# A change to a kernel

A Trainium2 kernel in raw Bass. Each change is traced through the code before it is run; then its result is given, and at the end why.

## The inputs

From the reference program:

~~~python
kernel_name = 'mk_decoder_preln_d1_seqx_r4_b667c4'
~~~

The reference program's inputs, by name, type and shape:

~~~text
x: float32 [4, 512, 256]
ctx_1024: float32 [4, 1601, 256]
L0_attn_Wz_f: float32 [256, 256]
L0_attn_bz_f: float32 [256]
L0_attn_Wh_f: float32 [256, 256]
L0_attn_bh_f: float32 [256]
L0_attn_Wz_b: float32 [256, 256]
L0_attn_bz_b: float32 [256]
L0_attn_Wh_b: float32 [256, 256]
L0_attn_bh_b: float32 [256]
L0_attn_W_out: float32 [512, 256]
L0_attn_b_out: float32 [256]
L0_xattn_Wq: float32 [256, 256]
L0_xattn_Wk: float32 [256, 256]
L0_xattn_Wv: float32 [256, 256]
L0_ffn_Wq: float32 [256, 512]
L0_ffn_bq: float32 [512]
L0_ffn_bn_gamma: float32 [64]
L0_ffn_bn_beta: float32 [64]
L0_ffn_sub_key0: float32 [32, 32]
L0_ffn_sub_key1: float32 [32, 32]
L0_ffn_expert_down: float32 [256, 256]
L0_ffn_expert_up: float32 [256, 256]
~~~

## The kernel

This version passes the check below. Parts that the changes do not touch are left out, as marked.

~~~python
import concourse.bass as bass
from concourse import mybir
from contextlib import ExitStack
F32 = mybir.dt.float32
F32R = mybir.dt.float32r
ALU = mybir.AluOpType
ACT = mybir.ActivationFunctionType
AX = mybir.AxisListType
P = 128
BATCH, SEQ, D = 4, 512, 256
TOKENS = BATCH * SEQ
TPB = SEQ // P
TILES = TOKENS // P
DC = D // P
CTX = 1601
CT = -(-CTX // P)
CLAST = CTX - (CT - 1) * P
CPAD = CTX + CTX % 2
PIECES = DC * -(-CTX // SEQ) + (CT - 1) // 2 + 1
RAW = 4
LN_EPS = BN_EPS = 1e-5
NORM_EPS = 1e-12
HEADS, QD = 8, 64
HALF = QD // 2
KEYS, TOPK, EXPERTS = 32, 4, 256
QC = HEADS * QD // P
ATT_SCALE = float(D) ** -0.5
class Stage:
    def __init__(self, nc, ctx, name):
        self.nc, self.ctx, self.name = nc, ctx, name
    def sb(self, name, shape, dt=F32):
        return self.ctx.enter_context(self.nc.sbuf_tensor(f"{self.name}_{name}", shape, dt))
    def ps(self, name, shape, dt=F32):
        return self.ctx.enter_context(self.nc.psum_tensor(f"{self.name}_{name}", shape, dt))
    def sem(self, name):
        return self.ctx.enter_context(self.nc.semaphore(f"{self.name}_{name}"))
# ... lines 37 to 51 left out
def split_products(pe, out, pairs):
    n = len(pairs)
    for i, ((lh, ll), (rh, rl)) in enumerate(pairs):
        pe.matmul(out, lh, rh, start=(i == 0), stop=False)
        pe.matmul(out, lh, rl, start=False, stop=False)
        last = pe.matmul(out, ll, rh, start=False, stop=(i == n - 1))
    return last
def rstd_head(dve, link, var, ve):
    link(dve.tensor_scalar(ve, var, LN_EPS, None, ALU.add))
def rstd_tail(dve, link, ve, root, y, t, u, rstd):
    link(dve.reciprocal(y, root))
    link(dve.tensor_tensor(t, y, y, ALU.mult))
    link(dve.scalar_tensor_tensor(out=u, in0=t, scalar=-0.5, in1=ve, op0=ALU.mult, op1=ALU.mult))
    return dve.scalar_tensor_tensor(out=rstd, in0=u, scalar=1.5, in1=y, op0=ALU.add, op1=ALU.mult)
def stage_gru(nc, keep, d):
    x_all, ident, mv2 = keep["x"], keep["ident"], keep["mv2"]
    Mh, Ml, WvTh, WvTl = keep["Mh"], keep["Ml"], keep["WvTh"], keep["WvTl"]
    q0h, q0l = keep["qT0"]
    with ExitStack() as ctx:
        st = Stage(nc, ctx, "gru")
# ... lines 72 to 81 left out
        mv1 = st.sb("mv1", [P, TILES, 2])
        stats2 = st.sb("stats2", [P, TILES, 6])
        ve, root, y0, t0, u0, rstd = (st.sb(n, [P, TILES]) for n in ("ve", "root", "y0", "t0", "u0", "rstd"))
        xn = st.sb("xn", [P, 2, TPB, D])
        xTh = st.sb("xTh", [P, 2, DC, SEQ], F32R)
        xTl = st.sb("xTl", [P, 2, DC, SEQ], F32R)
        z, c, sg, r, g = (st.sb(n, [P, 2, SEQ]) for n in ("z", "c", "sg", "r", "g"))
        hT = st.sb("hT", [P, 2, 2 * DC, SEQ])
        pT = st.ps("pT", [P, DC, SEQ])
        pP = st.ps("pP", [P, 4, SEQ])
        pO = st.ps("pO", [P, 2, 2, D])
        GATES = ("Wz_f", "Wh_f", "Wz_b", "Wh_b")
        def last_bank(t):
            return pO[:, t, 0] if t < 2 else pT[:, t - 2, 0:D]
        ld_x = [st.sem(f"ld_x{b}") for b in range(BATCH)]
        ld_w = [st.sem(f"ld_{n}") for n in GATES]
        ld_wa, ld_small, ld_wout = (st.sem(n) for n in ("ld_wa", "ld_small", "ld_wout"))
        dve_chain, ident_set, ident_ready = st.sem("dve_chain"), st.sem("ident_set"), st.sem("ident_ready")
        ve_ready, root_ready, nbias_ready = st.sem("ve_ready"), st.sem("root_ready"), st.sem("nbias_ready")
        wh_ready, wl_pool, wl_dve = st.sem("wh_ready"), st.sem("wl_pool"), st.sem("wl_dve")
        prep_mm, prep_hi, prep_lo = st.sem("prep_mm"), st.sem("prep_hi"), st.sem("prep_lo")
        xn_ready, xT_mm, xTh_ready, xTl_ready = (st.sem(n) for n in ("xn_ready", "xT_mm", "xTh_ready", "xTl_ready"))
        proj_mm, gates, relu_ready, g_ready, zg_ready, h_ready = (
            st.sem(n) for n in ("proj_mm", "gates", "relu_ready", "g_ready", "zg_ready", "h_ready"))
        ve2_ready, x0_mm, x0_high, x0_low, q0_mm, q0_high = (
            st.sem(n) for n in ("ve2_ready", "x0_mm", "x0_high", "x0_low", "q0_mm", "q0_high"))
        xb_ready, out_mm, x2_ready = st.sem("xb_ready"), st.sem("out_mm"), st.sem("x2_ready")
        ld_piece = [st.sem(f"ld_piece{n}") for n in range(RAW)]
        piece_hi, piece_lo, pad_set = st.sem("piece_hi"), st.sem("piece_lo"), st.sem("pad_set")
        pieces = context_pieces(d, keep, 0)
        FIRST = 6
        UNITS = 2 * DC
        def pieces_at(n):
            left = BATCH * UNITS - FIRST
            return range(PIECES * (n - FIRST) // left, PIECES * (n + 1 - FIRST) // left) if n >= FIRST else range(0)
        with nc.Block() as block:
# ... lines 118 to 134 left out
            def _(pool):
                pool.memset(ident[:], 0.0).then_inc(ident_set, 1)
                pool.wait_ge(ident_set, 1)
                pool.affine_select(out=ident[:], in_=ident[:], compare_op=ALU.not_equal, fill=1.0, base=0,
                                   pattern=[[-1, P]], channel_multiplier=1).then_inc(ident_ready, 1)
                for m in (0, 2):
                    pool.wait_ge(wh_ready, m + 1)
                    pool.tensor_tensor(wl[:, m], w[:, m], wh[:, m].bitcast(F32), ALU.subtract).then_inc(wl_pool, 1)
                for m in (keep["cTh"][0], keep["cTl"][0]):
                    pool.memset(m[:, :, CTX:CPAD].bitcast(F32), 0.0).then_inc(pad_set, 1)
                pool.wait_ge(pad_set, 2)
                pool.wait_ge(ld_small, 32)
                for b in range(BATCH):
                    for u in range(UNITS):
                        n = b * UNITS + u
                        for i in pieces_at(n):
                            pool.wait_ge(piece_hi, i + 1)
                            _, raw, hi, lo = pieces[i]
                            pool.tensor_tensor(lo, raw(i % RAW), hi.bitcast(F32), ALU.subtract).then_inc(piece_lo, 1)
                        pool.wait_ge(gates, 3 * n + 1)
                        pool.wait_ge(g_ready, n + 1)
                        pool.tensor_tensor(z[:, u % 2], z[:, u % 2], g[:, u % 2], ALU.mult).then_inc(zg_ready, 1)
                        if u == 1:
                            pool.wait_ge(xn_ready, b + 1)
                            xb = x_all[:, b * TPB:(b + 1) * TPB, :]
                            pool.tensor_tensor(xb, xb, bout[:].unsqueeze(1).broadcast_to([P, TPB, D]),
                                               ALU.add).then_inc(xb_ready, 1)
            @block.scalar
            def _(act):
                for m in (0, 2):
                    act.dma_start(w[:, m], d[GATES[m]].rearrange("(k p) n -> p k n", p=P)).then_inc(ld_w[m], 16)
                act.dma_start(bias[:], d["gate_bias"]).then_inc(ld_small, 16)
                act.dma_start(bout[:], d["b_out"].partition_broadcast(P)).then_inc(ld_small, 16)
                act.wait_ge(ve_ready, 1)
                act.activation(root[:, 0:TPB], ve[:, 0:TPB], ACT.Sqrt).then_inc(root_ready, 1)
                for m in range(2):
                    act.wait_ge(ld_w[m], 16)
                    act.activation(wh[:, m], w[:, m], ACT.Copy).then_inc(wh_ready, 1)
                def high(b):
                    act.wait_ge(xT_mm, b + 1)
                    if b >= 2:
                        act.wait_ge(proj_mm, 2 * UNITS * (b - 1))
                    for k in range(DC):
                        last = act.activation(xTh[:, b % 2, k], pT[:, k], ACT.Copy)
                    last.then_inc(xTh_ready, 1)
# ... lines 180 to 185 left out
                for b in range(BATCH):
                    for u in range(UNITS):
# ... lines 188 to 196 left out
                        act.activation(z[:, u % 2], zp, ACT.Sigmoid,
                                       bias=bias[:, 2 * way, ch:ch + 1]).then_inc(gates, 1)
                        act.activation(c[:, u % 2], zp, ACT.Sigmoid, scale=-1.0,
                                       bias=nbias[:, 2 * way, ch:ch + 1]).then_inc(gates, 1)
                        act.wait_ge(proj_mm, 2 * n + 2)
                        if n >= 2:
                            act.wait_ge(g_ready, n - 1)
                        act.activation(sg[:, u % 2], pP[:, (2 * n + 1) % 4], ACT.Sigmoid,
                                       bias=bias[:, 2 * way + 1, ch:ch + 1]).then_inc(gates, 1)
                        if n == 0:
                            act.wait_ge(ve_ready, 2)
                            act.activation(root[:, TPB:TILES], ve[:, TPB:TILES], ACT.Sqrt).then_inc(root_ready, 1)
                        if u == 2 and b + 1 < BATCH:
                            high(b + 1)
                        if n == UNITS - 1:
                            act.wait_ge(prep_mm, 1)
                            act.activation(Mh[:], pO[:, 0], ACT.Copy).then_inc(prep_hi, 1)
                            act.wait_ge(ld_wa, 48)
                            act.activation(WvTh[:], wvT[:], ACT.Copy).then_inc(prep_hi, 1)
                act.wait_ge(ve2_ready, 1)
                act.activation(root[:, 0:TPB], ve[:, 0:TPB], ACT.Sqrt).then_inc(root_ready, 1)
                for k in range(DC):
                    act.wait_ge(x0_mm, k + 1)
# ... lines 220 to 224 left out
            def _(dve):
                chained = [0]
                def link(ins):
                    chained[0] += 1
                    ins.then_inc(dve_chain, 1)
                    dve.wait_ge(dve_chain, chained[0])
                def moments(tiles, out, stat):
                    for t in tiles:
                        last = dve.bn_stats(stat[:, t], x_all[:, t])
                    link(last)
                    for t in tiles:
                        last = dve.bn_aggr(out[:, t], stat[:, t])
                    link(last)
                def normalise(b):
                    if b >= 2:
                        dve.wait_ge(xT_mm, b - 1)
                    for t in range(TPB):
                        i = b * TPB + t
                        last = dve.tensor_scalar(xn[:, b % 2, t], x_all[:, i], mv1[:, i, 0:1], rstd[:, i:i + 1],
                                                 ALU.subtract, ALU.mult)
                    last.then_inc(xn_ready, 1)
                def low(b):
                    dve.wait_ge(xTh_ready, b + 1)
                    if b >= 2:
                        dve.wait_ge(proj_mm, 2 * UNITS * (b - 1))
                    for k in range(DC):
                        last = dve.tensor_tensor(xTl[:, b % 2, k], pT[:, k], xTh[:, b % 2, k].bitcast(F32),
                                                 ALU.subtract)
                    last.then_inc(xTl_ready, 1)
                def weight_low(m):
                    dve.wait_ge(wh_ready, m + 1)
                    dve.tensor_tensor(wl[:, m], w[:, m], wh[:, m].bitcast(F32), ALU.subtract).then_inc(wl_dve, 1)
                def variances(n, a, e):
                    for b in range(a // TPB, e // TPB):
                        dve.wait_ge(ld_x[b], 16)
                    moments(range(a, e), mv1, stats)
                    dve.tensor_scalar(ve[:, a:e], mv1[:, a:e, 1], LN_EPS, None, ALU.add).then_inc(ve_ready, 1)
                    dve.wait_ge(ve_ready, n + 1)
                def inverse_roots(n, a, e):
                    dve.wait_ge(root_ready, n + 1)
                    link(rstd_tail(dve, link, ve[:, a:e], root[:, a:e], y0[:, a:e], t0[:, a:e], u0[:, a:e],
                                   rstd[:, a:e]))
                variances(0, 0, TPB)
                inverse_roots(0, 0, TPB)
                normalise(0)
                weight_low(1)
                low(0)
                dve.wait_ge(ld_small, 32)
                dve.tensor_scalar(nbias[:], bias[:], -1.0, None, ALU.mult).then_inc(nbias_ready, 1)
                weight_low(3)
                variances(1, TPB, TILES)
                def scan(b, u):
                    n = b * UNITS + u
                    dve.wait_ge(zg_ready, n + 1)
                    dve.wait_ge(gates, 3 * n + 2)
                    if b >= 2 and u == 0:
                        dve.wait_ge(out_mm, TPB * (b - 1))
                    keepg, add = c[:, u % 2], z[:, u % 2]
                    if u >= DC:
                        keepg, add = c[:, u % 2, ::-1], z[:, u % 2, ::-1]
                    dve.tensor_tensor_scan(hT[:, b % 2, u], keepg, add, 0.0, ALU.mult, ALU.add).then_inc(h_ready, 1)
                def residual(b):
                    dve.wait_ge(xb_ready, b + 1)
                    xb = x_all[:, b * TPB:(b + 1) * TPB, :]
                    if b < BATCH - 1:
                        for n in range(2):
                            dve.wait_ge(out_mm, TPB * b + 2 * (n + 1))
                            last = dve.tensor_tensor(xb[:, 2 * n:2 * n + 2], pO[:, n], xb[:, 2 * n:2 * n + 2], ALU.add)
                    else:
                        for t in range(TPB):
                            dve.wait_ge(out_mm, TPB * b + t + 1)
                            last = dve.tensor_tensor(xb[:, t], last_bank(t), xb[:, t], ALU.add)
                    last.then_inc(x2_ready, 1)
                    dve.wait_ge(x2_ready, b + 1)
                    if b < BATCH - 1:
                        moments(range(b * TPB, (b + 1) * TPB), mv2, stats2)
                for b in range(BATCH):
                    for u in range(UNITS):
# ... lines 303 to 305 left out
                        dve.tensor_scalar(r[:, u % 2], hp, bias[:, 2 * way + 1, ch:ch + 1], 0.0,
                                          ALU.add, ALU.max).then_inc(relu_ready, 1)
                        dve.wait_ge(relu_ready, n + 1)
                        if n >= 2:
                            dve.wait_ge(zg_ready, n - 1)
                        dve.scalar_tensor_tensor(out=g[:, u % 2], in0=sg[:, u % 2], scalar=0.5, in1=r[:, u % 2],
                                                 op0=ALU.min, op1=ALU.add).then_inc(g_ready, 1)
                        if n >= 1:
                            scan((n - 1) // UNITS, (n - 1) % UNITS)
                        if n == 0:
                            inverse_roots(1, TPB, TILES)
                            normalise(1)
                        if u == 1 and b + 2 < BATCH:
                            normalise(b + 2)
                        if u == 2 and b + 1 < BATCH:
                            low(b + 1)
                        if n == UNITS:
                            dve.wait_ge(prep_hi, 1)
                            dve.tensor_tensor(Ml[:], pO[:, 0], Mh[:].bitcast(F32), ALU.subtract).then_inc(prep_lo, 1)
                            dve.wait_ge(prep_hi, 2)
                            dve.tensor_tensor(WvTl[:], wvT[:], WvTh[:].bitcast(F32), ALU.subtract).then_inc(prep_lo, 1)
                        if u == 0 and b >= 2:
                            residual(b - 2)
                            if b == 2:
                                dve.tensor_scalar(ve[:, 0:TPB], mv2[:, 0:TPB, 1], LN_EPS, None, ALU.add)\
                                    .then_inc(ve2_ready, 1)
                    if b == BATCH - 1:
                        residual(b - 1)
                scan(BATCH - 1, UNITS - 1)
                dve.wait_ge(root_ready, 3)
                link(rstd_tail(dve, link, ve[:, 0:TPB], root[:, 0:TPB], y0[:, 0:TPB], t0[:, 0:TPB], u0[:, 0:TPB],
                               rstd[:, 0:TPB]))
                dve.wait_ge(xT_mm, BATCH - 1)
                for t in range(TPB):
                    last = dve.tensor_scalar(xn[:, 0, t], x_all[:, t], mv2[:, t, 0:1], rstd[:, t:t + 1],
                                             ALU.subtract, ALU.mult)
                last.then_inc(xn_ready, 1)
                for k in range(DC):
                    dve.wait_ge(x0_high, k + 1)
                    dve.tensor_tensor(xTl[:, 0, k], pP[:, k], xTh[:, 0, k].bitcast(F32), ALU.subtract).then_inc(x0_low, 1)
                residual(BATCH - 1)
                for k in range(DC):
# ... lines 348 to 350 left out
            def _(pe):
                def attention_weights():
                    pe.wait_ge(ld_wa, 48)
                    for ch in range(DC):
                        for k in range(DC):
                            last = pe.matmul(pO[:, 0, ch], wa[:, 0, k, ch * P:(ch + 1) * P], wa[:, 1, k],
                                             start=(k == 0), stop=(k == DC - 1))
                    last.then_inc(prep_mm, 1)
                def transposes(b):
                    pe.wait_ge(xn_ready, b + 1)
                    if b >= 1:
                        pe.wait_ge(xTl_ready, b)
                    for k in range(DC):
                        for t in range(TPB):
                            last = pe.transpose(pT[:, k, t * P:(t + 1) * P], xn[:, b % 2, t, k * P:(k + 1) * P],
                                                ident[:])
                    last.then_inc(xT_mm, 1)
                def output(b, t):
                    if t == 0:
                        pe.wait_ge(h_ready, UNITS * (b + 1))
                        if b >= 1:
                            pe.wait_ge(x2_ready, b)
                    for k in range(2 * DC):
                        last = pe.matmul(pO[:, t // 2, t % 2], hT[:, b % 2, k, t * P:(t + 1) * P], wout[:, k],
                                         start=(k == 0), stop=(k == 2 * DC - 1))
                    last.then_inc(out_mm, 1)
                def last_output(b):
                    pe.wait_ge(x2_ready, b)
                    for k in range(2 * DC):
                        if k == 2 * DC - 2:
                            pe.wait_ge(xn_ready, BATCH + 1)
                            pe.wait_ge(gates, 3 * BATCH * UNITS)
                            pe.wait_ge(relu_ready, BATCH * UNITS)
                            for c in range(DC):
                                for t in range(TPB):
                                    mm = pe.transpose(pP[:, c, t * P:(t + 1) * P], xn[:, 0, t, c * P:(c + 1) * P],
                                                      ident[:])
                                mm.then_inc(x0_mm, 1)
                        pe.wait_ge(h_ready, UNITS * b + k + 1)
                        for t in range(TPB):
# ... lines 391 to 433 left out
def stage_attention(nc, keep, d):
    x_all, ident, mv2, mv3 = keep["x"], keep["ident"], keep["mv2"], keep["mv3"]
# ... lines 436 to 438 left out
    KB = -(-CPAD // SEQ)
    RING = 3
    GROUPS = [range(i, min(i + 4, CT)) for i in range(0, CT, 4)]
    NG = len(GROUPS)
# ... lines 443 to 462 left out
    SLOTS = [at_tile(g) for g in range(TILES + 2)]
# ... lines 464 to 466 left out
    with ExitStack() as ctx:
        st = Stage(nc, ctx, "att")
        ve, root, y0, t0, u0, rstd = (st.sb(n, [P, TILES]) for n in ("ve", "root", "y0", "t0", "u0", "rstd"))
        xn = st.sb("xn", [P, TPB, D])
# ... lines 471 to 485 left out
        dve_chain, root_ready, ve_ready, xn_ready = (st.sem(n) for n in ("dve_chain", "root_ready", "ve_ready", "xn_ready"))
# ... lines 487 to 494 left out
        def pieces_at(g):
            b, q = g // TPB, -(-PIECES // TPB)
            if b + 1 >= BATCH:
                n = PIECES * (BATCH - 1) + g - TPB * (BATCH - 1)
                return range(n, min(n + 1, len(pieces)))
            return range(b * PIECES + min(q * (g % TPB), PIECES), b * PIECES + min(q * (g % TPB + 1), PIECES))
# ... lines 501 to 513 left out
        def wait_overwrite(eng, it):
            kind, a, i = it
            if kind == "X" and a >= 2:
                eng.wait_ge(bank_full, place[("Q", a - 1, DC - 1)] + 1)
            elif kind == "Q" and a >= 2:
                eng.wait_ge(score_mm, KB * TPB * (a - 1))
            elif kind == "P" and a >= 1:
                eng.wait_ge(value_mm, NG * (a - 1) + i + 1)
            elif kind == "V" and a >= 2:
                eng.wait_ge(bank_full, place[("O", a - 2, 0)] + 1)
        with nc.Block() as block:
            @block.sync
            def _(sp):
                for n, (src, raw, _, _) in enumerate(pieces):
                    if n >= RAW:
                        sp.wait_ge(piece_lo, n - RAW + 1)
                    sp.dma_start(raw(n % RAW), src).then_inc(ld_piece[n % RAW], 16)
            @block.gpsimd
            def _(pool):
                for m in (cTh[1], cTl[1]):
                    pool.memset(m[:, :, CTX:CPAD].bitcast(F32), 0.0).then_inc(pad_set, 1)
                for g in range(TILES):
                    for i in pieces_at(g):
                        pool.wait_ge(piece_hi, i + 1)
                        b = i // PIECES + 1
                        if 2 <= b < BATCH:
                            pool.wait_ge(value_mm, NG * TPB * (b - 1))
                        _, raw, hi, lo = pieces[i]
                        pool.tensor_tensor(lo, raw(i % RAW), hi.bitcast(F32), ALU.subtract).then_inc(piece_lo, 1)
            @block.scalar
            def _(act):
                act.wait_ge(ve_ready, 1)
                act.activation(root[:, TPB:], ve[:, TPB:], ACT.Sqrt).then_inc(root_ready, 1)
                def high(it):
                    n = place[it]
                    act.wait_ge(bank_full, n + 1)
                    wait_overwrite(act, it)
                    to, bank = half(it, 0, n)
                    act.activation(to, bank, ACT.Copy).then_inc(bank_high, 1)
                def values(g):
                    act.wait_ge(value_mm, NG * (g + 1))
                    act.wait_ge(rinv_ready, g + 1)
                    if g >= 2:
                        act.wait_ge(bank_full, place[("V", g - 2, 0)] + 1)
                    act.activation(val[:, g % 2], pA[:, 0:D], ACT.Copy, scale=rinv[:, g % 2:g % 2 + 1])\
                        .then_inc(val_ready, 1)
                for g in range(TILES + 2):
# ... lines 561 to 580 left out
                    if g == TILES - 1:
                        act.wait_ge(ve_ready, 2)
                        act.activation(root[:, 0:TPB], ve[:, 0:TPB], ACT.Sqrt).then_inc(root_ready, 1)
            @block.vector
            def _(dve):
                chained = [0]
                def link(ins):
                    chained[0] += 1
                    ins.then_inc(dve_chain, 1)
                    dve.wait_ge(dve_chain, chained[0])
                def inverse_roots(a, e):
                    return rstd_tail(dve, link, ve[:, a:e], root[:, a:e], y0[:, a:e], t0[:, a:e], u0[:, a:e],
                                     rstd[:, a:e])
                def normalise(b):
                    if b >= 2:
                        dve.wait_ge(bank_full, place[("X", b - 1, DC - 1)] + 1)
                    for t in range(TPB):
                        i = (b % BATCH) * TPB + t
                        mv = mv2 if b < BATCH else mv3
                        last = dve.tensor_scalar(xn[:, t], x_all[:, i], mv[:, i, 0:1], rstd[:, i:i + 1],
                                                 ALU.subtract, ALU.mult)
                    last.then_inc(xn_ready, 1)
                def low(it):
                    n = place[it]
                    dve.wait_ge(bank_high, halved[it] + 1)
                    wait_overwrite(dve, it)
                    to, bank = half(it, 1, n)
                    dve.tensor_tensor(to, bank, half(it, 0, n)[0].bitcast(F32), ALU.subtract).then_inc(bank_free, 1)
                def output(g):
                    n = place[("O", g, 0)]
                    dve.wait_ge(bank_full, n + 1)
                    dve.tensor_tensor(x_all[:, g], pR[:, n % RING, 0:D], x_all[:, g], ALU.add).then_inc(bank_free, 1)
                    dve.wait_ge(bank_free, n + 1)
                    link(dve.bn_stats(stats[:, g], x_all[:, g]))
                    dve.bn_aggr(mv3[:, g], stats[:, g]).then_inc(x3_ready, 1)
                def row_max(g):
                    h = g % 2
                    for j in range(KB):
                        dve.wait_ge(score_mm, KB * g + j + 1)
                        last = dve.tensor_reduce(mx[:, h, j:j + 1], pS[:, j * SEQ:min((j + 1) * SEQ, CTX)], AX.X, ALU.max)
                    link(last)
                    link(dve.tensor_reduce(tmax[:, h:h + 1], mx[:, h], AX.X, ALU.max))
                    dve.tensor_scalar(nmax[:, h:h + 1], tmax[:, h:h + 1], -ATT_SCALE, None, ALU.mult).then_inc(max_ready, 1)
# ... lines 624 to 628 left out
                link(last)
                dve.tensor_scalar(ve[:, TPB:], mv2[:, TPB:, 1], LN_EPS, None, ALU.add).then_inc(ve_ready, 1)
                for g in range(TILES + 2):
                    if 0 <= g - 1 < TILES:
# ... lines 633 to 644 left out
                    if g == 0:
                        dve.wait_ge(root_ready, 1)
                        link(inverse_roots(TPB, TILES))
                    if g % TPB == 0 and g // TPB + 1 < BATCH:
                        normalise(g // TPB + 1)
                    if g == TPB + 1:
                        dve.wait_ge(x3_ready, TPB)
                        dve.tensor_scalar(ve[:, 0:TPB], mv3[:, 0:TPB, 1], LN_EPS, None, ALU.add).then_inc(ve_ready, 1)
                    if g == TILES - 1:
                        dve.wait_ge(root_ready, 2)
                        link(inverse_roots(0, TPB))
                        normalise(BATCH)
            @block.tensor
            def _(pe):
# ... lines 659 to 672 left out
                def item(it):
# ... lines 674 to 691 left out
                    if kind == "X":
                        pe.wait_ge(xn_ready, a)
                        for t in range(TPB):
                            last = pe.transpose(bank[:, t * P:(t + 1) * P], xn[:, t, i * P:(i + 1) * P], ident[:])
# ... lines 696 to 721 left out
def stage_ffn(nc, keep, d):
    x_all, ident, mv3 = keep["x"], keep["ident"], keep["mv3"]
    wqh, wql = keep["wqh"], keep["wql"]
    PER = 2
    GROUPS = TILES // PER
    HALVES = 2 * HEADS
    ROW = KEYS + TOPK
    ABOVE = 8.0
    FIRSTS = EXPERTS // KEYS
    COLS = PER * P
    WEIGH, SUM = 5, 3
    PB = 3
    QS = BATCH * QC
    ES = BATCH * DC
    with ExitStack() as ctx:
        st = Stage(nc, ctx, "ffn")
# ... lines 738 to 747 left out
        ve, root, y0, t0, u0, rstd = (st.sb(n, [P, TILES]) for n in ("ve", "root", "y0", "t0", "u0", "rstd"))
        xn = st.sb("xn", [P, 2, TPB, D])
# ... lines 750 to 780 left out
        def query_bank(n):
            return pO[:, n % 4] if n % 4 < 2 else pS[:, n % 4 - 2]
        def expert_bank(m):
            return pO[:, m % 4] if m % 4 < 2 else pT[:, m % 4 - 2]
        ld_down, ld_small, ld_key, ld_up = st.sem("ld_down"), st.sem("ld_small"), st.sem("ld_key"), st.sem("ld_up")
        zeroed, pair_ready, const_ready, dve_chain = (st.sem(n) for n in ("zeroed", "pair_ready", "const_ready", "dve_chain"))
        ve_ready, root_ready, down_high, down_low = (st.sem(n) for n in ("ve_ready", "root_ready", "down_high", "down_low"))
        keyn_ready, key_mm, key_ready = st.sem("keyn_ready"), st.sem("key_mm"), st.sem("key_ready")
        xn_ready, xT_mm, xTh_ready, xTl_ready = (st.sem(n) for n in ("xn_ready", "xT_mm", "xTh_ready", "xTl_ready"))
# ... lines 790 to 800 left out
        ADD = WEIGH + 2
        POOL_ADDS = TILES - WEIGH
        FIRST_POOL, FIRST_ACT = 2, 4
        LEFT = TILES - WEIGH + 1
        LASTS = TILES - PER
        SHARE = 5
        def wait_query(eng, n, chunks):
            if n < FIRST_POOL:
                eng.wait_ge(q_ready_dve, QC * n + chunks)
            elif n < FIRST_ACT:
                eng.wait_ge(q_ready_pool, QC * (n - FIRST_POOL) + chunks)
            else:
                eng.wait_ge(q_ready_act, QC * (n - FIRST_ACT) + chunks)
        def outer(eng, i, a, b):
            n, t = i // PER, i % PER
            shape = [P, b - a, FIRSTS, KEYS]
            return eng.tensor_tensor(prod[:, i % PB, a:b].rearrange("p h (i j) -> p h i j", j=KEYS),
                                     first[:, n % 2, t, a:b].unsqueeze(3).broadcast_to(shape),
                                     second[:, n % 2, t, a:b].unsqueeze(2).broadcast_to(shape), ALU.mult)
        with nc.Block() as block:
            @block.sync
            def _(sp):
# ... lines 823 to 832 left out
                for i in range(TILES):
                    sp.wait_ge(y_ready, i + 1)
                    sp.dma_start(o[i], x_all[:, i]).then_inc(stored, 16)
                sp.wait_ge(stored, 16 * TILES)
            @block.gpsimd
            def _(pool):
# ... lines 839 to 856 left out
                def add_output(i):
                    pool.wait_ge(out_read, i + 1)
                    pool.tensor_tensor(x_all[:, i], y[:, i % 2], x_all[:, i], ALU.add).then_inc(y_ready, 1)
                for i in range(TILES):
                    n, t = i // PER, i % PER
# ... lines 862 to 878 left out
            def _(act):
                act.wait_ge(ve_ready, 1)
                act.activation(root[:, TPB:], ve[:, TPB:], ACT.Sqrt).then_inc(root_ready, 1)
                def high(b):
                    act.wait_ge(xT_mm, b)
                    for k in range(DC):
                        last = act.activation(xTs[b][0][:, k], pT[:, k], ACT.Copy)
                    last.then_inc(xTh_ready, 1)
                act.wait_ge(ld_small, 32)
                for b in range(BATCH):
# ... lines 889 to 895 left out
                    if b == 0:
                        act.wait_ge(ve_ready, 2)
                        act.activation(kroot[:], k2[:], ACT.Sqrt).then_inc(root_ready, 1)
                        act.wait_ge(ld_down, 16)
                        act.activation(dnh[:], down[:], ACT.Copy).then_inc(down_high, 1)
                act.wait_ge(ve_ready, 3)
                act.activation(broot[:], bve[:], ACT.Sqrt).then_inc(root_ready, 1)
                def normed(n):
                    for c in range(QC):
                        q = qT[:, c, n * COLS:(n + 1) * COLS]
                        act.activation(q, q, ACT.Identity, scale=bn[:, 0:1], bias=bn[:, 1:2])\
                            .then_inc(q_ready_act, 1)
                def squared(n):
                    if n >= 1:
                        act.wait_ge(norm_mm, n)
                    for c in range(QC):
                        wait_query(act, n, c + 1)
                        last = act.activation(sq[:, c], qT[:, c, n * COLS:(n + 1) * COLS], ACT.Square)
                    last.then_inc(sq_ready, 1)
                def norm_root(n):
                    act.wait_ge(n2_ready, n + 1)
                    act.activation(nroot[:, n % 2], n2[:, n % 2], ACT.Sqrt).then_inc(nroot_ready, 1)
                def exponentials(i):
                    n, t = i // PER, i % PER
                    act.wait_ge(s_ready, i + 1)
                    if n >= 2:
                        act.wait_ge(weights_ready, n - 1)
                    act.activation(e[:, n % 2, t], s[:, n % 2, t, :, 0:KEYS], ACT.Exp).then_inc(e_ready, 1)
                def read_output(i):
                    act.wait_ge(out_mm, i + 1)
                    if i >= 2:
                        act.wait_ge(y_ready, i - 1)
                    act.activation(y[:, i % 2], pO[:, i % 2, 0:D], ACT.Copy).then_inc(out_read, 1)
# ... lines 929 to 956 left out
            def _(dve):
                chained = [0]
                def note(ins):
                    ins.then_inc(dve_chain, 1)
                    chained[0] += 1
                    return chained[0]
                def need(count):
                    dve.wait_ge(dve_chain, count)
                def link(ins):
                    need(note(ins))
                def normalise(b):
                    if b >= 3:
                        dve.wait_ge(xT_mm, b - 2)
                    for t in range(TPB):
                        i = b * TPB + t
                        last = dve.tensor_scalar(xn[:, b % 2, t], x_all[:, i], mv3[:, i, 0:1], rstd[:, i:i + 1],
                                                 ALU.subtract, ALU.mult)
                    last.then_inc(xn_ready, 1)
                def low(b):
                    dve.wait_ge(xTh_ready, b)
                    for k in range(DC):
                        last = dve.tensor_tensor(xTs[b][1][:, k], pT[:, k], xTs[b][0][:, k].bitcast(F32), ALU.subtract)
                    last.then_inc(xTl_ready, 1)
                dve.tensor_scalar(ve[:, TPB:], mv3[:, TPB:, 1], LN_EPS, None, ALU.add).then_inc(ve_ready, 1)
                dve.wait_ge(root_ready, 1)
                link(rstd_tail(dve, link, ve[:, TPB:], root[:, TPB:], y0[:, TPB:], t0[:, TPB:], u0[:, TPB:], rstd[:, TPB:]))
                normalise(1)
                dve.wait_ge(ld_key, 64)
                link(dve.tensor_tensor(keysq[:], key[:], key[:], ALU.mult))
                link(dve.tensor_reduce(ku[:], keysq[:], AX.X, ALU.add))
                dve.tensor_scalar(k2[:], ku[:], NORM_EPS ** 2, None, ALU.max).then_inc(ve_ready, 1)
                for b in range(BATCH):
                    for j in range(QC):
# ... lines 990 to 996 left out
                    if b == 0:
                        dve.wait_ge(ve_ready, 2)
                        dve.wait_ge(root_ready, 2)
                        link(rstd_tail(dve, link, k2[:], kroot[:], ky[:], kt[:], ku[:], kinv[:]))
                        dve.tensor_scalar(keyn[:], key[:], kinv[:], None, ALU.mult).then_inc(keyn_ready, 1)
                        dve.wait_ge(down_high, 1)
                        dve.tensor_tensor(dnl[:], down[:], dnh[:].bitcast(F32), ALU.subtract).then_inc(down_low, 1)
                    if b == 1:
                        dve.wait_ge(key_mm, 1)
# ... lines 1006 to 1011 left out
                link(dve.tensor_tensor(diff[:], mv[:, 0:1], pB[:, 0:1], ALU.subtract))
                dve.tensor_scalar(bve[:], diff[:], diff[:], avg[:, 1:2], ALU.mult, ALU.add).then_inc(ve_ready, 1)
                dve.wait_ge(ve_ready, 3)
                dve.wait_ge(root_ready, 3)
                link(rstd_tail(dve, link, bve[:], broot[:], by[:], bt[:], bu[:], brstd[:]))
                link(dve.tensor_tensor(bn[:, 0:1], affine[:, 0:1], brstd[:], ALU.mult))
                dve.tensor_scalar(bn[:, 1:2], bn[:, 0:1], nmean[:], affine[:, 1:2], ALU.mult, ALU.add).then_inc(bn_ready, 1)
                dve.wait_ge(bn_ready, 1)
                def normed(n):
                    for c in range(QC):
                        q = qT[:, c, n * COLS:(n + 1) * COLS]
                        dve.tensor_scalar(q, q, bn[:, 0:1], bn[:, 1:2], ALU.mult, ALU.add).then_inc(q_ready_dve, 1)
                def squares(n):
                    dve.wait_ge(norm_mm, n + 1)
                    dve.tensor_scalar(n2[:, n % 2], pN[:, 0:PER * HALVES], NORM_EPS ** 2, None, ALU.max)\
                        .then_inc(n2_ready, 1)
# ... lines 1028 to 1102 left out
                def shared_products(i):
                    n, t = i // PER, i % PER
                    dve.wait_ge(weights_ready, n + 1)
                    dve.wait_ge(weight_mm, i - PB + 1)
                    a = note(outer(dve, i, 0, 1))
                    outer(dve, i, 1, SHARE)
                    last = prod[:, i % PB, 0, EXPERTS - 1:EXPERTS]
                    need(a)
                    dve.tensor_tensor(last, last, clamped[:, n % 2, t:t + 1], ALU.add).then_inc(prod_done, 1)
                def weigh(i):
                    dve.wait_ge(weight_mm, i + 1)
                    if i >= 2:
                        dve.wait_ge(out_mm, i - 1)
                    dve.tensor_tensor(hT[:, i % 2], pW[:, i % 2, 0:DC * P].rearrange("p (c n) -> p c n", n=P),
                                      gT[:, :, i * P:(i + 1) * P], ALU.mult).then_inc(h_ready, 1)
                def output(i):
                    dve.wait_ge(out_mm, i + 1)
                    dve.wait_ge(y_ready, i)
                    dve.tensor_tensor(x_all[:, i], pO[:, i % 2, 0:D], x_all[:, i], ALU.add).then_inc(y_ready, 1)
                norms_at, picked_at = [], []
                normed(0)
# ... lines 1124 to 1145 left out
            def _(pe):
                def transposes(b):
                    pe.wait_ge(xn_ready, b)
                    if b >= 2:
                        pe.wait_ge(xTl_ready, b - 1)
                    for k in range(DC):
                        for t in range(TPB):
                            last = pe.transpose(pT[:, k, t * P:(t + 1) * P], xn[:, b % 2, t, k * P:(k + 1) * P],
                                                ident[:])
                    last.then_inc(xT_mm, 1)
                def expert_product(m):
                    b, c = m // DC, m % DC
                    if m < 2:
                        pe.wait_ge(query_read, QS - 3 + m)
                    elif m < 4:
                        pe.wait_ge(xTl_ready, BATCH - 1)
                    else:
                        pe.wait_ge(gelu_ready, m - 3)
                    split_products(pe, expert_bank(m), [
                        ((dnh[:, k, c * P:(c + 1) * P], dnl[:, k, c * P:(c + 1) * P]), (xTs[b][0][:, k], xTs[b][1][:, k]))
                        for k in range(DC)]).then_inc(expert_mm, 1)
                def norms(n):
                    pe.wait_ge(sq_ready, n + 1)
                    if n >= 1:
                        pe.wait_ge(n2_ready, n)
                    for t in range(PER):
                        for c in range(QC):
                            a = t * HALVES + 4 * c
                            last = pe.matmul(pN[:, a:a + 4], sq[:, c, t * P:(t + 1) * P], group_of[:], start=True, stop=True)
                    last.then_inc(norm_mm, 1)
                def scores(i):
                    wait_query(pe, i // PER, QC)
                    if i >= 2:
                        pe.wait_ge(s_ready, i - 1)
                    for c in range(QC):
                        last = pe.matmul(pS[:, i % 2, c * P:(c + 1) * P], qT[:, c, i * P:(i + 1) * P], keyT[:],
                                         start=True, stop=True)
                    last.then_inc(score_mm, 1)
                def sum_heads(i):
                    if i >= 2:
                        pe.wait_ge(h_ready, i - 1)
                    pe.wait_ge(prod_done, 2 * (i + 1))
                    for c in range(DC):
                        for h in range(HEADS):
                            last = pe.matmul(pW[:, i % 2, c * P:(c + 1) * P], prod[:, i % PB, h, c * P:(c + 1) * P],
                                             ident[:], start=(h == 0), stop=(h == HEADS - 1))
                    last.then_inc(weight_mm, 1)
                def mix(i):
                    pe.wait_ge(h_ready, i + 1)
                    if i >= 2:
                        if i - 2 < POOL_ADDS:
                            pe.wait_ge(out_read, i - 1)
                        else:
                            pe.wait_ge(y_ready, i - 1)
                    for c in range(DC):
                        last = pe.matmul(pO[:, i % 2, 0:D], hT[:, i % 2, c], up[:, c], start=(c == 0), stop=(c == DC - 1))
                    last.then_inc(out_mm, 1)
# ... lines 1203 to 1257 left out
        st = Stage(nc, ctx, "keep")
# ... lines 1259 to 1269 left out
            def halves(i):
                for n in ("cTh", "cTl"):
                    keep.setdefault(n, []).append(att.sb(f"{n}{i}", [P, DC, CPAD], F32R))
                for n in ("cNh", "cNl"):
                    keep.setdefault(n, []).append(att.sb(f"{n}{i}", [P, CT, D], F32R))
# ... lines 1275 to 1285 left out
def dump(nc, x_all, out):
    with ExitStack() as c:
        s = c.enter_context(nc.semaphore("dumped"))
        with nc.Block() as block:
            @block.sync
            def _(sp):
                sp.dma_start(out.rearrange("b (t p) d -> p (b t) d", p=P), x_all[:]).then_inc(s, 16)
                sp.wait_ge(s, 16)
def layout(np, i):
    def by_feature(v):
        return v.reshape(-1, P).T
# ... lines 1297 to 1307 left out
def kernel(**inputs):
    import numpy as np
    import concourse.bacc as bacc
    from concourse.bass_utils import run_bass_kernel_spmd
    nc = bacc.Bacc("TRN2", target_bir_lowering=False, num_devices=1)
    arrays = layout(np, {n: np.asarray(v) for n, v in inputs.items()})
    d = {n: nc.dram_tensor(f"in_{n}", v.shape, mybir.dt.from_np(v.dtype), kind="ExternalInput").ap()
         for n, v in arrays.items()}
    d["out"] = nc.dram_tensor("out", (BATCH, SEQ, D), F32, kind="ExternalOutput").ap()
    program(nc, d)
    r = run_bass_kernel_spmd(nc, [{f"in_{n}": v for n, v in arrays.items()}], core_ids=[0])
    return r.results[0]["out"]
~~~

## The check

Each version is built for the chip and then run in the instruction-level simulator with its race detector on. The run must end, and the outputs must be finite and agree with the reference within bounds. A version can fail by a data race, a semaphore race, a deadlock, NaN or inf, wrong values, a read of memory that it has not written, or a refusal by the build. The simulator fills memory that was never written with NaN and refuses most reads of bytes that still belong to an earlier tile. The race detector takes semaphore waits and drains, with what follows from them, as order. Queue order serves between TensorE's matmuls and transposes, except in the row-tile case below; on another engine it does not order a compute instruction's write after an earlier compute instruction's read, whatever the distance. It also counts as data races, when nothing orders them, two engines on one PSUM bank and 32-partition quadrant, reads included; two matmuls from different row tiles of one tiling mode into one bank and quadrant; and two Pool instructions in which different Q7 cores both read or both write the same 16 partitions, the cores being counted from each operand's start partition. A wait on an engine's compute instruction covers its earlier compute instructions. Most reads of SBUF or PSUM bytes last written under another tensor's name are refused, padding included.

## Change 1, to the kernel above

~~~diff
--- before.py
+++ after.py
@@ -90,6 +90,7 @@
         pT = st.ps("pT", [P, DC, SEQ])
         pP = st.ps("pP", [P, 4, SEQ])
         pO = st.ps("pO", [P, 2, 2, D])
+        LATER = ((0, TPB, 2 * TPB), (2, 2 * TPB, TILES))
         GATES = ("Wz_f", "Wh_f", "Wz_b", "Wh_b")
         def last_bank(t):
             return pO[:, t, 0] if t < 2 else pT[:, t - 2, 0:D]
@@ -98,6 +99,7 @@
         ld_wa, ld_small, ld_wout = (st.sem(n) for n in ("ld_wa", "ld_small", "ld_wout"))
         dve_chain, ident_set, ident_ready = st.sem("dve_chain"), st.sem("ident_set"), st.sem("ident_ready")
         ve_ready, root_ready, nbias_ready = st.sem("ve_ready"), st.sem("root_ready"), st.sem("nbias_ready")
+        rstd_ready, xn_pool = st.sem("rstd_ready"), st.sem("xn_pool")
         wh_ready, wl_pool, wl_dve = st.sem("wh_ready"), st.sem("wl_pool"), st.sem("wl_dve")
         prep_mm, prep_hi, prep_lo = st.sem("prep_mm"), st.sem("prep_hi"), st.sem("prep_lo")
         xn_ready, xT_mm, xTh_ready, xTl_ready = (st.sem(n) for n in ("xn_ready", "xT_mm", "xTh_ready", "xTl_ready"))
@@ -144,6 +146,16 @@
                     pool.memset(m[:, :, CTX:CPAD].bitcast(F32), 0.0).then_inc(pad_set, 1)
                 pool.wait_ge(pad_set, 2)
                 pool.wait_ge(ld_small, 32)
+                def normalise(b):
+                    pool.wait_ge(rstd_ready, min(b, 2) + 1)
+                    if b >= 2:
+                        pool.wait_ge(xT_mm, b - 1)
+                    for t in range(TPB):
+                        i = b * TPB + t
+                        last = pool.tensor_scalar(xn[:, b % 2, t], x_all[:, i], mv1[:, i, 0:1], rstd[:, i:i + 1],
+                                                  ALU.subtract, ALU.mult)
+                    last.then_inc(xn_pool, 1)
+                normalise(1)
                 for b in range(BATCH):
                     for u in range(UNITS):
                         n = b * UNITS + u
@@ -154,8 +166,13 @@
                         pool.wait_ge(gates, 3 * n + 1)
                         pool.wait_ge(g_ready, n + 1)
                         pool.tensor_tensor(z[:, u % 2], z[:, u % 2], g[:, u % 2], ALU.mult).then_inc(zg_ready, 1)
+                        if u == 3 and b + 2 < BATCH:
+                            normalise(b + 2)
                         if u == 1:
-                            pool.wait_ge(xn_ready, b + 1)
+                            if b == 0:
+                                pool.wait_ge(xn_ready, 1)
+                            else:
+                                pool.wait_ge(xn_pool, b)
                             xb = x_all[:, b * TPB:(b + 1) * TPB, :]
                             pool.tensor_tensor(xb, xb, bout[:].unsqueeze(1).broadcast_to([P, TPB, D]),
                                                ALU.add).then_inc(xb_ready, 1)
@@ -203,9 +220,10 @@
                             act.wait_ge(g_ready, n - 1)
                         act.activation(sg[:, u % 2], pP[:, (2 * n + 1) % 4], ACT.Sigmoid,
                                        bias=bias[:, 2 * way + 1, ch:ch + 1]).then_inc(gates, 1)
-                        if n == 0:
-                            act.wait_ge(ve_ready, 2)
-                            act.activation(root[:, TPB:TILES], ve[:, TPB:TILES], ACT.Sqrt).then_inc(root_ready, 1)
+                        for m, (unit, a, e) in enumerate(LATER):
+                            if n == unit:
+                                act.wait_ge(ve_ready, m + 2)
+                                act.activation(root[:, a:e], ve[:, a:e], ACT.Sqrt).then_inc(root_ready, 1)
                         if u == 2 and b + 1 < BATCH:
                             high(b + 1)
                         if n == UNITS - 1:
@@ -235,12 +253,9 @@
                     for t in tiles:
                         last = dve.bn_aggr(out[:, t], stat[:, t])
                     link(last)
-                def normalise(b):
-                    if b >= 2:
-                        dve.wait_ge(xT_mm, b - 1)
+                def normalise_first():
                     for t in range(TPB):
-                        i = b * TPB + t
-                        last = dve.tensor_scalar(xn[:, b % 2, t], x_all[:, i], mv1[:, i, 0:1], rstd[:, i:i + 1],
+                        last = dve.tensor_scalar(xn[:, 0, t], x_all[:, t], mv1[:, t, 0:1], rstd[:, t:t + 1],
                                                  ALU.subtract, ALU.mult)
                     last.then_inc(xn_ready, 1)
                 def low(b):
@@ -262,17 +277,18 @@
                     dve.wait_ge(ve_ready, n + 1)
                 def inverse_roots(n, a, e):
                     dve.wait_ge(root_ready, n + 1)
-                    link(rstd_tail(dve, link, ve[:, a:e], root[:, a:e], y0[:, a:e], t0[:, a:e], u0[:, a:e],
-                                   rstd[:, a:e]))
+                    rstd_tail(dve, link, ve[:, a:e], root[:, a:e], y0[:, a:e], t0[:, a:e], u0[:, a:e],
+                              rstd[:, a:e]).then_inc(rstd_ready, 1)
                 variances(0, 0, TPB)
                 inverse_roots(0, 0, TPB)
-                normalise(0)
+                dve.wait_ge(rstd_ready, 1)
+                normalise_first()
                 weight_low(1)
                 low(0)
                 dve.wait_ge(ld_small, 32)
                 dve.tensor_scalar(nbias[:], bias[:], -1.0, None, ALU.mult).then_inc(nbias_ready, 1)
                 weight_low(3)
-                variances(1, TPB, TILES)
+                variances(1, *LATER[0][1:])
                 def scan(b, u):
                     n = b * UNITS + u
                     dve.wait_ge(zg_ready, n + 1)
@@ -312,11 +328,11 @@
                                                  op0=ALU.min, op1=ALU.add).then_inc(g_ready, 1)
                         if n >= 1:
                             scan((n - 1) // UNITS, (n - 1) % UNITS)
-                        if n == 0:
-                            inverse_roots(1, TPB, TILES)
-                            normalise(1)
-                        if u == 1 and b + 2 < BATCH:
-                            normalise(b + 2)
+                        for m, (unit, a, e) in enumerate(LATER):
+                            if n == unit - 1 and m >= 1:
+                                variances(m + 1, a, e)
+                            if n == unit + m:
+                                inverse_roots(m + 1, a, e)
                         if u == 2 and b + 1 < BATCH:
                             low(b + 1)
                         if n == UNITS:
@@ -332,7 +348,7 @@
                     if b == BATCH - 1:
                         residual(b - 1)
                 scan(BATCH - 1, UNITS - 1)
-                dve.wait_ge(root_ready, 3)
+                dve.wait_ge(root_ready, len(LATER) + 2)
                 link(rstd_tail(dve, link, ve[:, 0:TPB], root[:, 0:TPB], y0[:, 0:TPB], t0[:, 0:TPB], u0[:, 0:TPB],
                                rstd[:, 0:TPB]))
                 dve.wait_ge(xT_mm, BATCH - 1)
@@ -357,8 +373,10 @@
                                              start=(k == 0), stop=(k == DC - 1))
                     last.then_inc(prep_mm, 1)
                 def transposes(b):
-                    pe.wait_ge(xn_ready, b + 1)
-                    if b >= 1:
+                    if b == 0:
+                        pe.wait_ge(xn_ready, 1)
+                    else:
+                        pe.wait_ge(xn_pool, b)
                         pe.wait_ge(xTl_ready, b)
                     for k in range(DC):
                         for t in range(TPB):
@@ -378,7 +396,7 @@
                     pe.wait_ge(x2_ready, b)
                     for k in range(2 * DC):
                         if k == 2 * DC - 2:
-                            pe.wait_ge(xn_ready, BATCH + 1)
+                            pe.wait_ge(xn_ready, 2)
                             pe.wait_ge(gates, 3 * BATCH * UNITS)
                             pe.wait_ge(relu_ready, BATCH * UNITS)
                             for c in range(DC):
~~~

### Trace

**Step 1. Hunks in order.**
- `LATER = ((0, 4, 8), (2, 8, 16))`: two (unit, a, e) entries over `ve`, `root`, `rstd` columns.
- New semaphores `rstd_ready` and `xn_pool`.
- Pool gains `normalise(b)` for b = 1, 2, 3. It reads `x_all`, `mv1` and `rstd`, and writes `xn[:, b % 2]`. Calls: b=1 before the unit loop; b=2 and b=3 after the product at n=3 and n=7.
- The Pool bias add waits on `xn_ready` 1 for b=0, else on `xn_pool` b.
- ScalarE splits its second root into n=0 (columns 4:8) and n=2 (columns 8:16).
- VectorE keeps only `normalise_first`; the final `link` of `inverse_roots` becomes an increment of `rstd_ready`.
- Variances are split: tiles 4..7 early, tiles 8..15 at n=1. Roots are finished at n=0 and n=3.
- The last VectorE root wait becomes `len(LATER) + 2`.
- PE `transposes(b)` waits on `xn_ready` 1 or `xn_pool` b; `last_output` waits on `xn_ready` 2.

**Step 2. Semaphore totals.** Do the constants agree with the increments?
- `ve_ready` gets 1 from `variances(0, 0, 4)`, 2 from `variances(1, 4, 8)` and 3 from `variances(2, 8, 16)`. ScalarE waits `m + 2`: 2 at n=0, 3 at n=2.
- `root_ready` gets 1 at the start, 2 at n=0, 3 at n=2 and 4 after `ve2_ready`. VectorE waits 1, 2, 3, and finally len(LATER)+2 = 4.
- `rstd_ready` reaches 3. Pool waits `min(b, 2) + 1`: 2, 3, 3.
- `xn_pool` reaches 3. PE waits 1, 2, 3; the bias adds for b=1, 2, 3 wait the same.
- `xn_ready` is now 1 from `normalise_first` and 2 from the last normalisation, so `pe.wait_ge(xn_ready, 2)` names the right one.

Each semaphore has one incrementing engine, and no value is ambiguous.

**Step 3. When the VectorE branches fire.** With m=0, `n == unit - 1` would be n=-1 and `m >= 1` excludes it; `n == unit + m` is n=0, giving `inverse_roots(1, 4, 8)`. With m=1, `n == 1` gives `variances(2, 8, 16)` and `n == 3` gives `inverse_roots(2, 8, 16)`. Each fires once. At n=1 the variances wait on `ld_x[2]` and `ld_x[3]`, so both loads precede the statistics.

**Step 4. Startup cycle.** Pool sits in `normalise(1)` before producing any `zg_ready`. Does VectorE need `zg_ready` before it can raise `rstd_ready` to 2? At n=0 neither `if n >= 2` nor `if n >= 1: scan(...)` applies, so VectorE issues g(0) and goes on to `root_ready` 2. ScalarE raises that after its n=0 gates, which need `proj_mm` 2. Pool finished `wl` for m=0 and 2 before `normalise(1)`, so the projection weights do not depend on this wait. The start is acyclic on the printed lines.

**Step 5. Units 1 to 3.** ScalarE at n=2 waits for `ve_ready` 3 and then, in `high(1)`, for `xT_mm` 2. VectorE at n=1 passes g(1), then scan(0), which needs `zg_ready` 1; Pool gives this once `normalise(1)` is issued. Variances follow and release the root. `xT_mm` 2 needs `xn_pool` 1 and `xTl_ready` 1, both available. VectorE at n=2 then reaches `low(1)`, served by `high(1)`.

At n=3 Pool first issues z times g, making `zg_ready` 4, and only then waits in `normalise(2)` for `rstd_ready` 3. VectorE at n=3 needs `zg_ready` 2 for g and 3 for scan(2), then `root_ready` 3 from n=2. All of these are earlier than the blocked Pool call, so no cycle forms.

**Step 6. Later normalisations.** `normalise(3)` at n=7 waits on `rstd_ready` 3 and `xT_mm` 2. Batch 1 was transposed for `high(1)` at n=2, so it does not wait on n=7. `high(2)` at n=6 needs `xn_pool` 2, issued at n=3. `high(3)` at n=10 needs `xn_pool` 3, issued at n=7.

The PE unit loop that places `transposes(2)` is left out. If it stood before the projections of unit 3, Pool's later issue would close a cycle. Its use by `high(2)` at n=6 does not require that, but the exact place is not printed.

**Step 7. Who wrote what Pool reads?** `rstd[:, 4:8]` is written by the instruction carrying `rstd_ready` 2; `mv1` for those tiles is from earlier VectorE work covered by the same wait. `x_all` tiles 4..7 were waited through `ld_x[1]` on VectorE before that. For b=2 and 3 the same holds with `rstd_ready` 3 and `ld_x[2]`, `ld_x[3]`. `variances(2)` may write `mv1[:, 8:16]` while Pool reads `mv1[:, 4:8]`; the byte ranges differ. The stats columns are likewise separate by tile.

**Step 8. Overwrites of `xn`.** `normalise(2)` overwrites slot 0, written by VectorE and read by `transposes(0)`; `xT_mm` 1 covers both, since PE waited `xn_ready` 1. `normalise(3)` overwrites slot 1 behind `xT_mm` 2. The final VectorE write to slot 0 waits `xT_mm` 3; `transposes(2)` had waited `xn_pool` 2, so Pool's write is ordered too.

**Step 9. The bias add on `x_all`.** For b=0, `xn_ready` 1 covers VectorE's reads of tiles 0..3. For b=1, Pool must order its write after its own reads. Queue order is not enough, and the Trainium skill's GPSIMD page says consecutive Pool instructions are no barrier between cores. `pool.wait_ge(xn_pool, b)` is an actual completion wait on the last of four instructions. VectorE's statistics reads precede `rstd_ready`, already awaited by Pool. For b=2 and b=3 the counts 2 and 3 match.

**Step 10. The removed `link`.** `rstd_tail` still links y, t and u internally. The result of call 0 is read next by `normalise_first`, behind `dve.wait_ge(rstd_ready, 1)`. The other results are read on Pool only, behind `rstd_ready`. `chained` is raised only in `link`, so its count stays true. The late rewrite of `rstd[:, 0:4]` follows many completed VectorE waits covering `normalise_first`; Pool never reads those columns.

**Step 11. Operand legality.** Pool's `tensor_scalar` has fp32 SBUF input and output, and two `[P, 1]` fp32 SBUF scalars from `mv1` and `rstd`. No operand is in PSUM, which Pool could not touch. Every operand starts at partition 0, so each Q7 core handles the same partitions throughout. Shared-port blocking with VectorE costs time only. No tensor was added, and two more semaphores leave the printed GRU declarations below the 256 on the core, of which some are reserved.

**Step 12. Weighing.** The printed waits close the data orderings and counts. The riskiest new access is Pool rewriting `x_all` after its own normalisation reads, closed by `pool.wait_ge(xn_pool, b)`. The remaining doubt is the unprinted PE position of `transposes(2)` against Pool's call at unit 3. The forecast is a pass.

Verdict before the run: it passes the check (chance of passing: 87 in 100).

### Result

The version passed the check.

## Why change 1 passed

A near version deadlocked:

~~~text
DeadlockException: Deadlock detected!
simulate(): machine quiescent with 7 timeline(s) still parked — deadlock:
  Core 0: DVE waits for PL, PL waits for DVE.
  Core 0: DVE is stuck at I-502 (EventSemaphore, just before kernel.py:301): gru_zg_ready (Sem133) is 2 and must be >= 3. PL I-124 (TensorTensor, kernel.py:168) would add 1, but comes 7 instructions after I-115, where PL is stuck; 13 more instructions would add to it.
  Core 0: PL is stuck at I-115 (EventSemaphore, just before kernel.py:155): gru_rstd_ready (Sem117) is 2 and must be >= 3. DVE I-511 (TensorScalarPtr, kernel.py:65) would add 1, but comes 5 instructions after I-502, where DVE is stuck.
[cut]
~~~

From that version to this one:

~~~diff
--- before.py
+++ after.py
@@ -167,5 +167,5 @@
                         pool.wait_ge(g_ready, n + 1)
                         pool.tensor_tensor(z[:, u % 2], z[:, u % 2], g[:, u % 2], ALU.mult).then_inc(zg_ready, 1)
-                        if u == 1 and b + 2 < BATCH:
+                        if u == 3 and b + 2 < BATCH:
                             normalise(b + 2)
                         if u == 1:
~~~

The weakest place is the loop between Pool and VectorE around the third group of inverse roots. `normalise(2)` on Pool waits for `rstd_ready` 3. VectorE raises it only in `inverse_roots(2, 8, 16)`, reached at n=3 by `if n == unit + m`, and in that same trip `scan(2)` comes first and waits for `zg_ready` 3. Pool's stream is in order, so it must issue the product for n=2 before it blocks on the root. The line `if u == 3 and b + 2 < BATCH:` ensures this: the products for n=0 to 3, which bring `zg_ready` to 4, stand before the call.

The near version has `u == 1`, so Pool meets the wait after n=1. Its message shows both ends. VectorE is at I-502 with `gru_zg_ready` 2 where 3 is needed; Pool is at I-115 with `gru_rstd_ready` 2 where 3 is needed. Each missing increment stands behind the other engine's blocked wait: I-124 on Pool and I-511 on VectorE.

The deciding rule comes from the code and the message: an increment placed after a blocked wait in one engine's stream cannot fire until that wait is met. The bias add is separately ordered after Pool's reads by `pool.wait_ge(xn_pool, b)`.

On a chip. No chip run of this version is shown, and a pass in the simulator leaves that open.

The trace in hindsight. The forecast was right. Step 5 decided it: at n=3 Pool makes `zg_ready` 4 before waiting in `normalise(2)`, while VectorE needs only 2 for g and 3 for `scan(2)`; the near version's message shows exactly this margin lost. One remark in step 7 is false but harmless: `variances(2, 8, 16)` cannot run while Pool reads `mv1[:, 4:8]` in `normalise(1)`, because it follows `scan(0)`, whose wait for `zg_ready` 1 covers Pool's earlier instructions. Step 6 left open the unprinted PE position of `transposes(2)`; the completed run settles that it closes no cycle. Steps 4 and 6 relied in part on left-out projection lines, and step 11 estimated the semaphore total without counting it; the build's success settles that it fits.

To carry over. When work that waits on another engine's late result moves into an in-order stream, list the increments that stream still owes and check that the producer needs none of them before it raises the awaited semaphore.
